# A change to a kernel

A Trainium2 kernel in raw Bass. Each change is traced through the code before it is run; then its result is given, and at the end why.

## The inputs

From the reference program:

~~~python
kernel_name = 'mk_flamingo_gated_d2_seqx_r8_73eee4'
~~~

The reference program's inputs, by name, type and shape:

~~~text
x: float32 [4, 256, 512]
ctx_4096: float32 [4, 64, 512]
mask_1x1xSxS2_ff0: float32 [1, 1, 256, 64]
g_xattn: float32 [2]
g_ffn: float32 [2]
L0_xattn_Wq: float32 [512, 4096]
L0_xattn_Wk: float32 [512, 512]
L0_xattn_Wv: float32 [512, 512]
L0_xattn_Wo: float32 [4096, 512]
L0_ffn_Wg: float32 [1376, 512]
L0_ffn_Wu: float32 [1376, 512]
L0_ffn_Wd: float32 [512, 1376]
L0_ffn_ag: float32 [1376]
L0_ffn_au: float32 [1376]
L0_ffn_ad: float32 [512]
L1_xattn_q_proj_w: float32 [4096, 512]
L1_xattn_k_proj_w: float32 [1024, 512]
L1_xattn_v_proj_w: float32 [1024, 512]
L1_xattn_o_proj_w: float32 [512, 4096]
L1_xattn_q_norm_w: float32 [128]
L1_xattn_k_norm_w: float32 [128]
L1_ffn_W_gate: float16 [1792, 512]
L1_ffn_W_up: float16 [1792, 512]
L1_ffn_W_down: float16 [512, 1792]
~~~

## The kernel

This version passes the check below. Parts that the changes do not touch are left out, as marked.

~~~python
from contextlib import ExitStack
import concourse.bass as bass
from concourse import mybir
F32 = mybir.dt.float32
F32R = mybir.dt.float32r
F16 = mybir.dt.float16
ALU = mybir.AluOpType
ACT = mybir.ActivationFunctionType
AX_X = mybir.AxisListType.X
P = 128
BATCH, SEQ, DM = 4, 256, 512
CTX = 64
HD = 128
HEADS = 32
KV0, KV1 = 4, 8
KC = DM // P
NT = BATCH * SEQ // P
TB = SEQ // P
# ... lines 19 to 24 left out
UNITS0 = PAIRS0 * BATCH
# ... lines 26 to 31 left out
def flamingo_two_layers(nc, x, ctxT, mask, g_xattn, g_ffn, wq0, wk0, wv0, wo0, wg0T, wu0T, wd0T,
                        ag, au, ad, wq1T, wk1T, wv1T, wo1T, qnorm, knorm, wg1T, wu1T, wd1T, out):
    ctx = ExitStack()
    def sem(name):
        return ctx.enter_context(nc.semaphore(name))
    def sb(stack, name, shape, dt=F32):
        return stack.enter_context(nc.sbuf_tensor(name, shape, dt))
    def f32(ap):
        return ap.bitcast(F32)
    with ctx:
        x_sb = sb(ctx, "x_sb", [P, NT, DM])
        xT_hi = sb(ctx, "xT_hi", [P, KC, NT * P], F32R)
        xT_lo = sb(ctx, "xT_lo", [P, KC, NT * P], F32R)
        cT_hi = sb(ctx, "cT_hi", [P, KC, BATCH * CTX], F32R)
        cT_lo = sb(ctx, "cT_lo", [P, KC, BATCH * CTX], F32R)
        ident = sb(ctx, "ident", [P, P])
        stage = sb(ctx, "stage", [P, RING, CHUNK])
        kv_stage = sb(ctx, "kv_stage", [P, 2, KC, HD])
        ln_out = sb(ctx, "ln_out", [P, 4, DM])
        ln_stats = sb(ctx, "ln_stats", [P, NT, 6])
# ... lines 52 to 59 stand in the diff
        qn_w = sb(ctx, "qn_w", [P, 1])
        kn_w = sb(ctx, "kn_w", [P, 1])
        kscale = sb(ctx, "kscale", [P, 1])
        ag_sb = sb(ctx, "ag_sb", [P, NF0])
        au_sb = sb(ctx, "au_sb", [P, NF0])
        ad_row = sb(ctx, "ad_row", [P, DM])
        tgad = sb(ctx, "tgad", [P, DM])
        r0 = ExitStack()
        wq_hi = sb(r0, "wq_hi", [P, 2, KC, 2 * HD], F32R)
# ... lines 69 to 108 left out
                t["scaled"] = sb(r, "scaled", [P, 2, DM])
# ... lines 110 to 112 left out
        ffn_t = [ffn_buffers(0, ("hi", "lo")), ffn_buffers(1, ("hi",), behind=2 * VW + K1 + 3 * Q1 + 4 * L1)]
# ... lines 114 to 145 left out
        sum1 = sb(r1, "sum1", [P, TB * GH1])
        rinv1 = sb(r1, "rinv1", [P, TB * GH1])
        r1.close()
        def bank(name):
            return ctx.enter_context(nc.psum_tensor(name, [P, 512], F32))
        bank_ss = ctx.enter_context(nc.psum_tensor("bank_s", [P, 3, 512], F32))
        bank_s = [bank_ss[:, 0, :], bank_ss[:, 1, :]]
        bank_t = [bank("bank_t0"), bank("bank_t1"), bank("bank_t2")]
# ... lines 154 to 161 stand in the diff
        s_ctx = sem("ctx_loaded")
        s_small = sem("small_loaded")
        s_kvst = sem("kv_stage_loaded")
        s_out = sem("out_stored")
        s_ident = sem("ident_ready")
        s_half = sem("neg_half_ready")
        s_tg = sem("tg_ready")
# ... lines 169 to 174 stand in the diff
        a_wkv_hi, a_wkv_lo = sem("a_wkv_hi"), sem("a_wkv_lo")
        a_q, a_qhi, a_qlo = sem("a_q"), sem("a_q_hi"), sem("a_q_lo")
        a_s, a_max, a_exp = sem("a_scores"), sem("a_max"), sem("a_exp")
        a_rec, a_gain, a_dup = sem("a_recip"), sem("a_gain"), sem("a_dup")
        a_t, a_thi, a_tlo = sem("a_pT"), sem("a_pT_hi"), sem("a_pT_lo")
# ... lines 180 to 184 left out
        F = [{k: sem(f"f{n}_{k}") for k in ("gu_hi", "wd_hi", "gate", "up", "silu", "h", "h_hi", "h_lo", "down",
# ... lines 186 to 192 left out
        b_s, b_cross, b_add, b_log, b_mask = sem("b_scores"), sem("b_q_k_lo"), sem("b_added"), sem("b_logit"), sem("b_masked")
# ... lines 194 to 234 left out
        NFS = (NF0, NF1)
# ... lines 236 to 254 left out
        for n, (dmas, _, _) in enumerate(stream):
            slot_sum[n % RING] += 16 * len(dmas)
            landed.append(slot_sum[n % RING])
        def chunk_wait(eng, k, per=0, it=0):
            eng.wait_ge(s_stage[k % RING], landed[k] + (it * (landed[k + per] - landed[k]) if per else 0))
        block = ctx.enter_context(nc.Block())
        def load_kv(sp, n):
            if 1 <= n <= KV0:
                sp.wait_ge(a_wkv_lo, n)
            elif n > KV0:
                sp.wait_ge(b_wkv_lo, n - KV0)
# ... lines 266 to 269 left out
        def _(sp):
            x_rows = x.rearrange("(t p) d -> t p d", p=P)
            for t in range(TB):
                sp.dma_start(x_sb[:, t, :], x_rows[t]).then_inc(s_x[t], 16)
            load_kv(sp, 0)
            sp.dma_start(prob[:, 0, :, 0:BATCH * CTX], ctxT.rearrange("(c p) n -> p c n", p=P)).then_inc(s_ctx, 16)
            for t in range(TB, NT):
                sp.dma_start(x_sb[:, t, :], x_rows[t]).then_inc(s_x[t], 16)
# ... lines 278 to 299 left out
                    sp.dma_start(dst, src).then_inc(s_stage[n % RING], 16)
            o_rows = out.rearrange("(t p) d -> t p d", p=P)
            for t in range(NT):
# ... lines 303 to 312 stand in the diff
            ve.wait_ge(l_mv, NT * k + 2 * b + 2)
            ve.tensor_scalar(ln_var[:, 2 * b:2 * b + 2], ln_mv[:, 2 * b:2 * b + 2, 1], EPS, None,
                             ALU.add).then_inc(l_var, 1)
        def po_ln(po, k, b):
# ... lines 317 to 322 stand in the diff
                ve.wait_ge(l_tr, NT * k + 2 * b - 2)
            for t in (2 * b, 2 * b + 1):
                ve.tensor_scalar(ln_out[:, t % 4, :], x_sb[:, t, :], ln_mv[:, t, 0:1], ln_rstd[:, t:t + 1],
                                 ALU.subtract, ALU.mult).then_inc(l_xn, 1)
        def pe_ln(pe, k, b, banks):
            for t in (2 * b, 2 * b + 1):
                pe.wait_ge(l_xn, NT * k + t + 1)
                for c in range(KC):
                    mm = pe.transpose(banks[t % 2][:, c * P:(c + 1) * P], ln_out[:, t % 4, c * P:(c + 1) * P], ident[:, :])
                mm.then_inc(l_tr, 1)
        def ac_ln(ac, k, b, banks):
            for t in (2 * b, 2 * b + 1):
                ac.wait_ge(l_tr, NT * k + t + 1)
                ac.activation(xT_hi[:, :, t * P:(t + 1) * P], banks[t % 2][:, :].rearrange("p (c n) -> p c n", c=KC),
                              ACT.Copy).then_inc(l_hi, 1)
        def ve_ln_lo(ve, k, b, banks):
            for t in (2 * b, 2 * b + 1):
                ve.wait_ge(l_hi, NT * k + t + 1)
# ... lines 341 to 349 stand in the diff
                   lambda eng, t: eng.wait_ge(b_acc, 1 + 2 * BATCH * KV1 - NT + t + 1))
        def project(pe, out_ap, lhs, rhs, chunks=range(KC), first=True, last=True):
            (l_h, l_l), (r_h, r_l) = lhs, rhs
            for c in chunks:
                passes = [(l_h, r_h), (l_h, r_l)] + ([(l_l, r_h)] if l_l else [])
                for n, (a, b) in enumerate(passes):
                    mm = pe.matmul(out_ap, a(c), b(c), start=first and c == chunks[0] and n == 0,
# ... lines 357 to 361 left out
        def pe_q(pe, g, blk, part):
            par, slot_, hh, half = (blk // 4) % 2, blk % 4, blk % 2, blk % 4 // 2
            if part == 0:
                if slot_ == 0:
                    pe.wait_ge(a_wq_lo, per_g(PAIRS0, g) + blk // 4 + 1)
                pe.wait_ge(a_qlo, per_g(UNITS0, g) + blk)
            mm = project(pe, bank_a[:, :],
# ... lines 369 to 371 left out
            if part == 1:
                mm.then_inc(a_q, 1)
        def pe_scores(pe, g, i, j):
            b, hh, c = i % 4, j // 2, j % 2
            s = (b // 2) * 2 + hh
            if c == 0:
                pe.wait_ge(a_qlo, per_g(UNITS0, g) + (i // 4) * 4 + s + 1)
# ... lines 379 to 382 left out
            pe.wait_ge(a_exp, per_g(4 * UNITS0, g) + 4 * i + j + 1)
            q0 = (b % 2) * SEQ + c * P
            for n, (q, kk) in enumerate(((qT_hi, k_hi), (qT_hi, k_lo), (qT_lo, k_hi))):
                mm = pe.matmul(bank_s[j % 2][:, 0:KVL0], q[:, s, q0:q0 + P], kk[:, b, :], start=n == 0, stop=n == 2)
            mm.then_inc(a_s, 1)
# ... lines 388 to 397 left out
        def pe_pT(pe, g, i, step, last):
            c = PT_ORDER[step]
            if step == 0:
                pe.wait_ge(a_dup, per_g(UNITS0, g) + i + 1)
                if i - 1 in VT_JOBS and not last:
                    pe.wait_ge(a_vTc, per_g(3, g) + 3 + VT_JOBS.index(i - 1) + 1)
                if i - 1 in K_JOBS and not last:
                    pe.wait_ge(a_klo, per_g(3, g) + 3 + K_JOBS.index(i - 1) + 1)
            if step == 1:
                if i - 1 in V_JOBS and not last:
                    pe.wait_ge(a_vlo, per_g(BATCH, g) + BATCH + V_JOBS.index(i - 1) + 1)
                if i == 0:
                    pe.wait_ge(a_vlo, per_g(BATCH, g) + BATCH)
            if step == 2:
                if last and i >= TAIL:
                    pe.wait_ge(a_qlo, KV0 * UNITS0)
                else:
                    pe.wait_ge(a_tlo, per_g(3 * UNITS0, g) + 3 * i + 1)
            for j in range(4):
                mm = pe.transpose(pT_bank_of(i, step, last)[:, j * P:(j + 1) * P], pT_chunk(i, j, c), ident[:, :])
            mm.then_inc(a_t, 1)
        def pe_pv(pe, g, i, last):
            b, done, bank = i % 4, per_g(3 * UNITS0, g) + 3 * i, pv_bank_of(i, last)
# ... lines 421 to 424 left out
            for c in range(2):
# ... lines 426 to 429 left out
                mm = pe.matmul(bank[:, :], v_hi[:, b, c], pT_lo[:, c], start=False, stop=c == 1)
            mm.then_inc(a_pv, 1)
        def pe_wo(pe, g, i, hh):
            par = (i // 4) % 2
# ... lines 434 to 437 left out
            for c in range(TB):
                pe.wait_ge(a_acc, per_g(4 * UNITS0, g) + 4 * i + 2 * hh + c + 1)
                q0 = hh * SEQ + c * P
                for n, (o, w) in enumerate(((oT_hi, wo_hi), (oT_hi, wo_lo), (oT_lo, wo_hi))):
                    mm = pe.matmul(wo_bank[c][:, :], o[:, q0:q0 + P], w[:, par, hh, :], start=n == 0, stop=n == 2)
# ... lines 443 to 458 left out
        def pe_v(pe, bank, b):
            for q in range(NCH0):
                mm = pe.transpose(bank[:, q * P:(q + 1) * P], vT[:, b, q, :], ident[:, :])
            mm.then_inc(a_v, 1)
# ... lines 463 to 490 left out
        def pe_tail0(pe, g):
            for i in (12, 13):
# ... lines 493 to 495 left out
                pe_pT(pe, g, i + 1, 0, True)
                pe_wo(pe, g, i, 0)
                pe_scores(pe, g, i + 2, 2)
                pe_scores(pe, g, i + 2, 3)
                pe_pT(pe, g, i + 1, 1, True)
# ... lines 501 to 519 stand in the diff
            pe.wait_ge(s_clo, 1)
            pe_k(pe, k_bank[2], 2)
            pe_ln(pe, 0, 1, ln0_banks[1])
            pe_vT(pe, vT_bank[2], 2)
            pe.wait_ge(l_lo, 4)
            pe_k(pe, k_bank[0], 0)
            pe_ln(pe, 0, 2, ln0_banks[0])
            pe_vT(pe, vT_bank[0], 0)
            pe_ln(pe, 0, 3, ln0_banks[1])
            pe.wait_ge(l_lo, NT)
# ... lines 530 to 560 left out
        def split_hi(ac, dst, src, done):
            ac.activation(dst, src, ACT.Copy).then_inc(done, 1)
# ... lines 563 to 574 left out
        def ac_exp(ac, g, i, j):
            ac.wait_ge(a_max, per_g(4 * UNITS0, g) + 4 * i + j + 1)
            if j == 0 and i >= 2:
                ac.wait_ge(a_t, per_g(3 * UNITS0, g) + 3 * (i - 1))
                ac.wait_ge(a_gain, per_g(UNITS0, g) + i - 1)
            ac.activation(prob[:, i % 2, j, 0:KVL0], bank_s[j % 2][:, 0:KVL0], ACT.Exp, bias=nmax[:, j:j + 1],
                          accum_out=rsum[:, i % 2, j:j + 1]).then_inc(a_exp, 1)
# ... lines 582 to 612 left out
        def ac_pT(ac, g, i, step, last):
            ac.wait_ge(a_t, per_g(3 * UNITS0, g) + 3 * i + step + 1)
            ac.activation(pT_hi[:, PT_ORDER[step], :], pT_bank_of(i, step, last)[:, :], ACT.Copy).then_inc(a_thi, 1)
        def ac_o(ac, g, i, last):
            ac.wait_ge(a_pv, per_g(UNITS0, g) + i + 1)
# ... lines 618 to 646 left out
        def ac_tail0(ac, g):
            for i in (12, 13):
# ... lines 649 to 670 stand in the diff
                ac_v(ac, 0, b, v_bank[b % 2])
            ac_q(ac, 0, 1)
            ac_exp(ac, 0, 0, 0)
            ac_exp(ac, 0, 0, 1)
            ac_q(ac, 0, 2)
            ac_exp(ac, 0, 0, 2)
            ac_exp(ac, 0, 0, 3)
# ... lines 678 to 688 left out
        def ve_max(ve, g, i, j):
            ve.wait_ge(a_s, per_g(4 * UNITS0, g) + 4 * i + j + 1)
            ve.tensor_reduce(nmax[:, j:j + 1], bank_s[j % 2][:, 0:KVL0], AX_X, ALU.max, negate=True).then_inc(a_max, 1)
        def ve_gain(ve, g, i):
            ve.wait_ge(a_exp, per_g(4 * UNITS0, g) + 4 * i + 4 + 2)
            ve.reciprocal(rinv[:, :], rsum[:, i % 2, :]).then_inc(a_rec, 1)
            ve.wait_ge(a_rec, per_g(UNITS0, g) + i + 1)
            ve.tensor_scalar(gain[:, i % 2, :], rinv[:, :], tg[:, 0:1], None, ALU.mult).then_inc(a_gain, 1)
        def ve_q(ve, g, blk):
            ve.wait_ge(a_qhi, per_g(UNITS0, g) + blk + 1)
            ve.scalar_tensor_tensor(out=qT_lo[:, blk % 4, :], in0=bank_a[:, :], scalar=SCALE,
                                    in1=f32(qT_hi[:, blk % 4, :]), op0=ALU.mult, op1=ALU.subtract).then_inc(a_qlo, 1)
        def ve_k(ve, g, step, bank, n):
            ve.wait_ge(a_khi, per_g(3, g) + step + 1)
# ... lines 703 to 706 left out
        def ve_add0(ve, g, i, hh, c):
            t, j = TB * (i % 4) + c, 2 * hh + c
            ve.wait_ge(a_wo, per_g(4 * UNITS0, g) + 4 * i + j + 1)
            if j == 0:
                ve.wait_ge(a_gain, per_g(UNITS0, g) + i + 1)
            if hh == 1:
                ve.wait_ge(a_acc, per_g(4 * UNITS0, g) + 4 * i + c + 1 + 2)
            ve.scalar_tensor_tensor(out=x_sb[:, t, :], in0=wo_bank[c][:, :], scalar=gain[:, i % 2, j:j + 1],
                                    in1=x_sb[:, t, :], op0=ALU.mult, op1=ALU.add).then_inc(a_acc, 1)
        def ve_pT(ve, g, i, step, last):
            c, bank = PT_ORDER[step], pT_bank_of(i, step, last)
            ve.wait_ge(a_thi, per_g(3 * UNITS0, g) + 3 * i + step + 1)
            if c < 2:
                ve.tensor_tensor(pT_lo[:, c, :], bank[:, :], f32(pT_hi[:, c, :]), ALU.subtract).then_inc(a_tlo, 1)
            else:
                ve.tensor_tensor(pT_hi[CTX:P, c, :], bank[CTX:P, :], f32(pT_hi[CTX:P, c, :]),
                                 ALU.subtract).then_inc(a_tlo, 1)
        def ve_o(ve, g, i, last):
            ve.wait_ge(a_ohi, per_g(UNITS0, g) + i + 1)
            ve.tensor_tensor(oT_lo[:, :], pv_bank_of(i, last)[:, :], f32(oT_hi[:, :]), ALU.subtract).then_inc(a_olo, 1)
        def ve_unit0(ve, g, i, last):
# ... lines 728 to 739 left out
            if last and i == TAIL - 1:
                for step in range(3):
                    ve_pT(ve, g, i + 1, step, last)
# ... lines 743 to 745 left out
                if i in V_JOBS:
                    ve_v(ve, g + 1, V_JOBS.index(i), v_bank[0])
# ... lines 748 to 788 stand in the diff
            for b in range(BATCH):
                ve_v(ve, 0, b, v_bank[b % 2])
# ... lines 791 to 807 left out
        def split_lo(po, dst, src, hi, done):
            po.tensor_tensor(dst, src, f32(hi), ALU.subtract).then_inc(done, 1)
# ... lines 810 to 820 left out
        def po_dup(po, g, i):
            po.wait_ge(a_exp, per_g(4 * UNITS0, g) + 4 * i + 4 + 2)
            po.tensor_tensor(prob[:, i % 2, :, KVL0:NCH0 * P], prob[:, i % 2, :, SEQ:KVL0],
                             ones[:, 0:1].rearrange("p (j n) -> p j n", n=1).broadcast_to([P, 4, CTX]),
                             ALU.mult).then_inc(a_dup, 1)
# ... lines 826 to 832 left out
            if not last and i == 4:
                po_wkv(po, wkv_hi, wkv_lo, a_wkv_hi, a_wkv_lo, g + 2)
# ... lines 835 to 844 stand in the diff
            with po.Fori(0, KV0 - 1) as g:
                for i in range(UNITS0):
                    po_unit0(po, g, i, False)
            for i in range(TAIL):
                po_unit0(po, KV0 - 1, i, True)
            po_tail0(po, KV0 - 1)
        def steps(eng, nf, step):
            for half in range(2):
# ... lines 853 to 859 left out
                for m in range(first + 2 * rounds + 3, end):
                    step(m, m, 0, 0)
        def ffn_ln(n, ms):
            for k, b, at in [(2 * n + 1, 2, 0)] + [(2, 0, NFS[0])] * (n == 0):
# ... lines 864 to 866 left out
        def pe_gu(pe, n, m, ms):
            t, s = ffn_t[n], F[n]
# ... lines 869 to 880 stand in the diff
            pe.wait_ge(s["h_lo"], m + 1)
            pe.wait_ge(s["wd_lo" if n == 0 else "wd_hi"], m + 1)
            passes = [("h_hi", "wd_hi"), ("h_lo", "wd_hi")] + ([("h_hi", "wd_lo")] if n == 0 else [])
            for q in range(4):
# ... lines 885 to 910 stand in the diff
                if finish:
                    pe.wait_ge(l_lo, NT * finish[0] + 2 * finish[1] + 2)
            steps(pe, NFS[n], step)
        def ac_gu(ac, n, m, ms, it, per):
            t, s = ffn_t[n], F[n]
            k = ffn_at[n]["gu", ms]
            chunk_wait(ac, k, per, it)
            if ms >= 2:
                ac.wait_ge(s["up"], m - 1)
            ac.activation(t["gu_hi"][:, ms % 2], gu_view(slot(k) if n == 0 else slot16(k)),
                          ACT.Copy).then_inc(s["gu_hi"], 1)
# ... lines 922 to 933 left out
        def ac_silu(ac, n, m, ms):
            t, s = ffn_t[n], F[n]
# ... lines 936 to 942 stand in the diff
            total = 2 * NFS[n]
            x_done(ac)
            ac_wd(ac, n, 0, 0, 0, 0)
            ac_silu(ac, n, 0, 0)
            ac_gu(ac, n, 2, 2, 0, 0)
            ac_wd(ac, n, 1, 1, 0, 0)
# ... lines 949 to 955 stand in the diff
                    ac_gu(ac, n, m + 3, ms + 3, it, per)
                if ms + 2 < total:
# ... lines 958 to 967 left out
            steps(ac, NFS[n], step)
        def ve_h(ve, n, m, ms):
            t, s = ffn_t[n], F[n]
            half, par = ms // NFS[n], ms % 2
# ... lines 972 to 982 stand in the diff
        def ve_ffn_x(ve, n, half):
            t, s = ffn_t[n], F[n]
            for q in range(4):
                tile = 4 * half + q
                ve.wait_ge(s["acc"], tile + 1)
# ... lines 988 to 1000 stand in the diff
            ve_h(ve, n, 0, 0)
            after_first(ve)
# ... lines 1003 to 1009 stand in the diff
                    ve_ln_stats(ve, k, b, lambda t: x_after[k](ve, t))
                for k, b in begin:
                    ve_ln_norm(ve, k, b)
                if ms % nf == nf - 1:
                    ve_ffn_x(ve, n, ms // nf)
            steps(ve, nf, step)
        def po_gu(po, m, ms):
            t, s = ffn_t[0], F[0]
            po.wait_ge(s["gu_hi"], m + 1)
# ... lines 1019 to 1024 left out
        def po_ffn(po, n):
# ... lines 1026 to 1030 left out
            def step(m, ms, it, per):
# ... lines 1032 to 1044 left out
                begin, _ = ffn_ln(n, ms)
# ... lines 1046 to 1060 left out
        def pe_q1(pe, jj, i, part):
# ... lines 1062 to 1064 left out
            for hh in range(2):
                mm = project(pe, (bank_a, bank_b)[part][:, hh * SEQ:(hh + 1) * SEQ],
# ... lines 1067 to 1078 left out
        def pe_s1(pe, jj, i, part, first=False):
            n = 2 * nth(jj, i) + part
            if not first:
                pe.wait_ge(b_add, n)
            if part == 0 and i % BATCH == 0:
                pe.wait_ge(b_klo, group(jj, i) + 1)
            pe.wait_ge(b_qlo, n + 1)
            pe.wait_ge(b_q2, n + 1)
            for h in (2 * part, 2 * part + 1):
                for c in range(TB):
                    for lo, q in enumerate((q1T_hi, q1T_lo)):
                        mm = pe.matmul(s1_block(i, h, c), q[:, h, c * P:(c + 1) * P], kq_moving(i, h, c, lo),
                                       start=lo == 0, stop=lo == 1)
            mm.then_inc(b_s, 1)
        p1T_even = (p1T_hi, p1T_lo)
        p1T_odd = tuple(t[:, :, :, :].rearrange("p w c n -> p w (c n)")[:, :, 0:SEQ] for t in (wk1_hi, wk1_lo))
        def pe_p1T(pe, jj, i, last):
# ... lines 1096 to 1102 left out
            for hp in range(2):
                for c in range(TB):
                    at = c * GH1 + 2 * hp
                    mm = pe.transpose(t1_bank[:, (hp * TB + c) * P:(hp * TB + c + 1) * P],
                                      prob1n[:, at:at + 2, :].rearrange("p a n -> p (a n)"), ident[:, :])
            mm.then_inc(b_t, 1)
        def pe_vw(pe, jj, n, h, first=False):
# ... lines 1110 to 1117 left out
            for k, (a, w) in enumerate(((v[0], wo1_hi), (v[0], wo1_lo), (v[1], wo1_hi))):
                mm = pe.matmul(w1_bank[:, :], a, w[:, h, :], start=k == 0, stop=k == 2)
            mm.then_inc(b_w, 1)
        def pe_o1(pe, jj, i, c, buf=p1T_even):
# ... lines 1122 to 1126 left out
            for hp in range(2):
                for k, (p, w) in enumerate(((buf[0], vw_hi), (buf[0], vw_lo), (buf[1], vw_hi))):
                    mm = pe.matmul(o1_bank[:, :], p[:, hp, c * P:(c + 1) * P], w[:, i // 2 % 2, i % 2, hp, :],
                                   start=hp == 0 and k == 0, stop=hp == 1 and k == 2)
            mm.then_inc(b_o, 1)
        def pe_krow(pe, pair, bank):
            pe.wait_ge(b_wkv_lo, 2 * pair + 1)
            for c in range(2):
                mm = project(pe, bank[:, c * 2 * HD:(c + 1) * 2 * HD],
# ... lines 1136 to 1143 left out
        def pe_kT(pe, pair, parity, bank):
            pe.wait_ge(b_kn, pair + 1)
            for c in range(2):
                mm = pe.transpose(bank[:, c * P:(c + 1) * P], k_row[:, c, parity, :], ident[:, :])
            mm.then_inc(b_kT, 1)
# ... lines 1149 to 1172 left out
        def pe_tail1(pe, jj):
            pe_p1T(pe, jj, 4, True)
            pe_s1(pe, jj, 6, 0)
# ... lines 1176 to 1178 left out
            pe_s1(pe, jj, 6, 1)
            pe_vw(pe, jj, 3, 1)
            pe_q1(pe, jj, 7, 1)
            pe_s1(pe, jj, 7, 0)
# ... lines 1183 to 1200 stand in the diff
            pe.wait_ge(b_acc, 1 + 2 * BATCH * KV1)
        def pe_attn1(pe):
            pe.wait_ge(F[0]["h"], 2 * NF0 + 2)
            pe_krow(pe, 0, kv1_bank)
            pe_v1(pe, 0, 0, bank_s[0])
            pe_q1(pe, 0, 0, 0)
            pe.wait_ge(F[0]["x"], NT)
# ... lines 1208 to 1219 left out
            pe.wait_ge(l_lo, 2 * NT + 6)
# ... lines 1221 to 1227 left out
            pe.wait_ge(l_lo, 3 * NT)
# ... lines 1229 to 1234 left out
        def ac_q1(ac, jj, i, part):
# ... lines 1236 to 1239 left out
            ac.activation(q1T_2hi[:, 2 * part:2 * part + 2, :], f32(q1T_hi[:, 2 * part:2 * part + 2, :]), ACT.Copy,
                          scale=2.0).then_inc(b_q2, 1)
        def ac_p1T(ac, jj, i, buf=p1T_even):
# ... lines 1243 to 1248 left out
        def ac_vw(ac, jj, n, h):
            ac.wait_ge(b_w, jj * 16 + n * 4 + h + 1)
            for rows, (a, b, c) in vw_halves(n, h):
                ac.activation(vw_hi[rows, a, b, c, :], w1_bank[rows, :], ACT.Copy).then_inc(b_whi, 1)
# ... lines 1253 to 1256 left out
        def ac_cross(ac, jj, i, part, first=False):
# ... lines 1258 to 1261 left out
        def ac_exp1(ac, jj, i, first=False):
# ... lines 1263 to 1339 left out
        def ac_tail1(ac, jj):
            ac_p1T(ac, jj, 4)
            ac_cross(ac, jj, 6, 0)
            ac_vw(ac, jj, 3, 0)
# ... lines 1344 to 1346 left out
            ac_vw(ac, jj, 3, 1)
            ac_q1(ac, jj, 7, 1)
            ac_cross(ac, jj, 7, 0)
# ... lines 1350 to 1362 stand in the diff
            ac_krow(ac, 0, kv1_bank)
            ac_v1(ac, 0, bank_s[0])
            ac.wait_ge(F[0]["x"], NT)
# ... lines 1366 to 1368 left out
            ac_kT(ac, 0, 1, bank_s[1])
            ac_vw(ac, 0, 0, 0)
# ... lines 1371 to 1398 left out
        def ve_p1T(ve, jj, i, buf=p1T_even):
            ve.wait_ge(b_thi, nth(jj, i) + 1)
            ve.tensor_tensor(buf[1][:, :, :], t1_bank[:, :].rearrange("p (h n) -> p h n", h=2), f32(buf[0][:, :, :]),
                             ALU.subtract).then_inc(b_tlo, 1)
        def ve_s1(ve, jj, i, part):
            n = 2 * nth(jj, i) + part + 1
            ve.wait_ge(b_cross, n)
            for h in (2 * part, 2 * part + 1):
                for c in range(TB):
                    gram = s1_block(i, h, c)[:, P:2 * P]
                    at = place1(h, i)
                    mm = ve.scalar_tensor_tensor(out=gram, in0=gram, scalar=1.0, in1=ident[:, :], op0=ALU.mult,
# ... lines 1411 to 1417 left out
        def ve_log_max(ve, jj, i):
            ve.wait_ge(b_mask, nth(jj, i) + 1)
            ve.tensor_reduce(mx1[:, :], logit[:, i % 2], AX_X, ALU.max).then_inc(b_max, 1)
# ... lines 1421 to 1426 left out
        def ve_vw(ve, jj, n, h):
            at = jj * 32 + n * 8 + 2 * h
            for half, (rows, (a, b, c)) in enumerate(vw_halves(n, h)):
                ve.wait_ge(b_whi, at + half + 1)
                ve.tensor_tensor(vw_lo[rows, a, b, c, :], w1_bank[rows, :], f32(vw_hi[rows, a, b, c, :]),
                                 ALU.subtract).then_inc(b_wlo, 1)
        def ve_add1(ve, jj, i, c):
            t = TB * (i % BATCH) + c
            ve.wait_ge(b_o, 2 * nth(jj, i) + c + 1)
            ve.scalar_tensor_tensor(out=x_sb[:, t, :], in0=o1_bank[:, :], scalar=tg[:, 1:2],
                                    in1=x_sb[:, t, :], op0=ALU.mult, op1=ALU.add).then_inc(b_acc, 1)
# ... lines 1438 to 1442 left out
        def ve_knorm(ve, pair):
            ve.wait_ge(b_krms, pair + 1)
            rows = k_row[:, :, :, :].rearrange("p c w n -> p (c w) n")
            ve.tensor_tensor(rows, rows, wide(k_rms[:, :], HD), ALU.mult).then_inc(b_kn, 1)
# ... lines 1447 to 1457 left out
        def ve_unit1(ve, jj, i, last):
# ... lines 1459 to 1482 left out
            if i == V1_UNITS[1] and not last:
                ve_v1(ve, 2 * jj + 2, t1_bank)
            ve_add1(ve, jj, i, 1)
# ... lines 1486 to 1491 stand in the diff
            ve_rec1(ve, jj, 5)
            ve_vw(ve, jj, 3, 0)
            ve_q1(ve, jj, 7, 0)
            ve_s1(ve, jj, 6, 1)
# ... lines 1496 to 1523 stand in the diff
                ve_add1(ve, jj, 7, c)
        def ve_attn1(ve):
            ve_kss(ve, 0)
            ve_ln_stats(ve, 2, 2, lambda t: x_after[2](ve, t))
            ve_v1(ve, 0, bank_s[0])
            ve_knorm(ve, 0)
            ve_q1(ve, 0, 0, 0)
            ve_ln_norm(ve, 2, 2)
# ... lines 1532 to 1558 left out
        def po_pow(po, out_ap, in_ap, done, wait, value):
            po.wait_ge(wait, value)
            po.tensor_tensor(out_ap, in_ap, neg_half[:, 0:in_ap.shape[1]], ALU.pow).then_inc(done, 1)
        def po_rms(po, jj, i):
            po_pow(po, q_rms[:, :], q_var[:, :], b_rms, b_var, nth(jj, i) + 1)
        def po_log_rms(po, jj, i):
            po.wait_ge(b_rms, nth(jj, i) + 1)
            po.wait_ge(b_add, 2 * nth(jj, i) + 2)
# ... lines 1567 to 1575 left out
        def po_norm1(po, jj, i, first=False):
# ... lines 1577 to 1579 left out
            po.tensor_tensor(prob1n[:, :, :], prob1[:, :, :], wide(rinv1[:, :], CTX), ALU.mult).then_inc(b_norm, 1)
# ... lines 1581 to 1615 left out
        def po_tail1(po, jj):
            po_log_sub(po, jj, 5)
            po_norm1(po, jj, 5)
            po_rms(po, jj, 6)
# ... lines 1620 to 1631 stand in the diff
            po_pow(po, k_rms[:, :], k_var[:, :], b_krms, b_kvar, 1)
            po_ln(po, 2, 2)
            po_ln(po, 2, 3)
# ... lines 1635 to 1642 left out
            with po.Fori(0, KV1 // 2 - 1) as jj:
                for i in range(UNITS1):
                    po_unit1(po, jj, i, False)
            for i in range(BATCH):
                po_unit1(po, KV1 // 2 - 1, i, True)
            po_tail1(po, KV1 // 2 - 1)
        @block.gpsimd
# ... lines 1650 to 1660 stand in the diff
            split_lo(po, cT_lo[:, :, :], prob[:, 0, :, 0:BATCH * CTX], cT_hi[:, :, :], s_clo)
            for b in range(1, BATCH):
                po_ln(po, 0, b)
            po.wait_ge(l_xn, NT)
# ... lines 1665 to 1672 left out
        def _(ac):
# ... lines 1674 to 1691 left out
            ac.activation(tg[:, :], gates[:, :], ACT.Tanh).then_inc(s_tg, 1)
# ... lines 1693 to 1697 left out
            ac_ffn(ac, 1, lambda eng: eng.wait_ge(b_wlo, 4 * BATCH * KV1))
        @block.vector
        def _(ve):
# ... lines 1701 to 1723 left out
            ve.tensor_scalar(tgad[:, :], ad_row[:, :], tg[:, 2:3], None, ALU.mult).then_inc(F[0]["tgad"], 1)
# ... lines 1725 to 1731 left out
        def _(pe):
# ... lines 1733 to 1773 left out
~~~

## The check

Each version is built for the chip and then run in the instruction-level simulator with its race detector on. The run must end, and the outputs must be finite and agree with the reference within bounds. A version can fail by a data race, a semaphore race, a deadlock, NaN or inf, wrong values, a read of memory that it has not written, or a refusal by the build. The simulator fills memory that was never written with NaN and refuses most reads of bytes that still belong to an earlier tile.

## Change 1, to the kernel above

~~~diff
--- before.py
+++ after.py
@@ -52,8 +52,10 @@
         ln_mv = sb(ctx, "ln_mv", [P, NT, 2])
         ln_var = sb(ctx, "ln_var", [P, NT])
         ln_rstd = sb(ctx, "ln_rstd", [P, NT])
+        ln_bias = sb(ctx, "ln_bias", [P, NT])
         neg_half = sb(ctx, "neg_half", [P, NT])
         ones = sb(ctx, "ones", [P, 1])
+        neg_one = sb(ctx, "neg_one", [P, 2])
         gates = sb(ctx, "gates", [P, 4])
         tg = sb(ctx, "tg", [P, 4])
         mask_sb = sb(ctx, "mask_sb", [P, TB, CTX])
@@ -154,8 +156,9 @@
         bank_o = bank_ss[:, 2, :]
         bank_a, bank_b = bank("bank_a"), bank("bank_b")
         t1_bank, w1_bank, o1_bank, kv1_bank = bank_t[0], bank_t[1], bank_t[2], bank_o
-        ffn_g, ffn_u = [bank_s[0], bank_s[1]], [bank_o, bank_a]
-        ffn_acc = [bank_t[0], bank_t[1], bank_t[2], bank_b]
+        ffn_g = [(bank_s[0], bank_s[1]), (bank_a, bank_s[0])]
+        ffn_u = [(bank_o, bank_a), (bank_b, bank_s[1])]
+        ffn_acc = [(*bank_t, bank_b), (*bank_t, bank_o)]
         pT_bank, wo_bank = [bank_t[0], bank_t[1], bank_t[0]], [bank_b, bank_t[2]]
         s_stage = [sem(f"stage_loaded{i}") for i in range(RING)]
         s_x = [sem(f"x_loaded{i}") for i in range(NT)]
@@ -169,6 +172,7 @@
         s_ksc = sem("kscale_ready")
         s_chi, s_clo = sem("ctx_hi"), sem("ctx_lo")
         l_stats, l_mv, l_var, l_rstd = sem("ln_stats_done"), sem("ln_mv_done"), sem("ln_var_done"), sem("ln_rstd_done")
+        l_nmean, l_bias = sem("ln_negated_mean_done"), sem("ln_bias_done")
         l_xn, l_tr, l_hi, l_lo = sem("ln_out_done"), sem("ln_transposed"), sem("ln_hi_done"), sem("ln_lo_done")
         a_wq_hi, a_wq_lo = sem("a_wq_hi"), sem("a_wq_lo")
         a_wo_hi, a_wo_lo = sem("a_wo_hi"), sem("a_wo_lo")
@@ -303,10 +307,14 @@
                 sp.wait_ge(F[1]["x"], t + 1)
                 sp.dma_start(o_rows[t], x_sb[:, t, :]).then_inc(s_out, 16)
             sp.wait_ge(s_out, 16 * NT)
+        def ve_ln_sums(ve, t, x_ready):
+            x_ready(t)
+            ve.bn_stats(ln_stats[:, t, :], x_sb[:, t, :]).then_inc(l_stats, 1)
         def ve_ln_stats(ve, k, b, x_ready):
             for t in (2 * b, 2 * b + 1):
-                x_ready(t)
-                ve.bn_stats(ln_stats[:, t, :], x_sb[:, t, :]).then_inc(l_stats, 1)
+                ve_ln_sums(ve, t, x_ready)
+            ve_ln_var(ve, k, b)
+        def ve_ln_var(ve, k, b):
             for t in (2 * b, 2 * b + 1):
                 ve.wait_ge(l_stats, NT * k + t + 1)
                 ve.bn_aggr(ln_mv[:, t, :], ln_stats[:, t, :]).then_inc(l_mv, 1)
@@ -317,6 +325,22 @@
             po.wait_ge(l_var, BATCH * k + b + 1)
             po.tensor_tensor(ln_rstd[:, 2 * b:2 * b + 2], ln_var[:, 2 * b:2 * b + 2], neg_half[:, 0:2],
                              ALU.pow).then_inc(l_rstd, 1)
+        def po_ln_bias(po, k, b, nmean_done):
+            po.wait_ge(l_var, BATCH * k + b + 1)
+            po.tensor_tensor(ln_bias[:, 2 * b:2 * b + 2], ln_mv[:, 2 * b:2 * b + 2, 0], neg_one[:, 0:2],
+                             ALU.mult).then_inc(l_nmean, 1)
+            po_ln(po, k, b)
+            po.wait_ge(l_nmean, nmean_done)
+            po.wait_ge(l_rstd, BATCH * k + b + 1)
+            po.tensor_tensor(ln_bias[:, 2 * b:2 * b + 2], ln_bias[:, 2 * b:2 * b + 2], ln_rstd[:, 2 * b:2 * b + 2],
+                             ALU.mult).then_inc(l_bias, 1)
+        def ac_ln_norm(ac, k, b, bias_done):
+            ac.wait_ge(l_bias, bias_done)
+            if b > 0:
+                ac.wait_ge(l_xn, NT * k + 2 * b)
+            for t in (2 * b, 2 * b + 1):
+                ac.activation(ln_out[:, t % 4, :], x_sb[:, t, :], ACT.Identity, bias=ln_bias[:, t:t + 1],
+                              scale=ln_rstd[:, t:t + 1]).then_inc(l_xn, 1)
         def ve_ln_norm(ve, k, b):
             ve.wait_ge(l_rstd, BATCH * k + b + 1)
             if BATCH * k + b >= 2:
@@ -341,9 +365,9 @@
                 ve.tensor_tensor(xT_lo[:, :, t * P:(t + 1) * P], banks[t % 2][:, :].rearrange("p (c n) -> p c n", c=KC),
                                  f32(xT_hi[:, :, t * P:(t + 1) * P]), ALU.subtract).then_inc(l_lo, 1)
         ln0_banks = ((bank_t[0], bank_t[1]), (bank_s[0], bank_s[1]))
-        ln1_banks = (bank_s[0], bank_s[1])
+        ln1_banks = ((bank_s[0], bank_s[1]), (bank_t[0], bank_t[1]))
         ln2_banks = (bank_t[0], bank_t[2])
-        ln3_banks = (bank_a, bank_b)
+        ln3_banks = ((bank_a, bank_b), (bank_o, bank_t[1]))
         x_after = (lambda eng, t: eng.wait_ge(s_x[t], 16),
                    lambda eng, t: eng.wait_ge(a_acc, 4 * (KV0 * UNITS0 - BATCH + t // TB) + TB + t % TB + 1 + 2),
                    lambda eng, t: eng.wait_ge(F[0]["x"], t + 1),
@@ -501,19 +525,23 @@
                 pe_pT(pe, g, i + 1, 2, True)
                 pe_wo(pe, g, i, 1)
             pe_pv(pe, g, 14, True)
-            pe_pT(pe, g, 15, 0, True)
+            for step in range(3):
+                pe_pT(pe, g, 15, step, True)
             pe_wo(pe, g, 14, 0)
             pe.wait_ge(a_exp, 4 * KV0 * UNITS0 + 2)
-            pe_ln(pe, 1, 0, ln1_banks)
-            pe_pT(pe, g, 15, 1, True)
-            pe_pT(pe, g, 15, 2, True)
-            pe.wait_ge(l_lo, NT + 2)
-            pe_ln(pe, 1, 1, ln1_banks)
+            pe_ln(pe, 1, 0, ln1_banks[0])
             pe_wo(pe, g, 14, 1)
             pe_pv(pe, g, 15, True)
         def pe_tail0_ffn(pe, g):
+            pe.wait_ge(l_hi, NT + 2)
+            pe_gu_half(pe, 0, 0, 0, 0, NT + 2)
             pe_wo(pe, g, 15, 0)
+            pe_gu_half(pe, 0, 1, 1, 0, NT + 2)
+            pe_ln(pe, 1, 1, ln1_banks[1])
             pe_wo(pe, g, 15, 1)
+            pe.wait_ge(l_hi, NT + 4)
+            pe_gu_half(pe, 0, 0, 0, SEQ, NT + 4)
+            pe_gu_half(pe, 0, 1, 1, SEQ, NT + 4)
         def pe_attn0(pe):
             pe_ln(pe, 0, 0, ln0_banks[0])
             pe.wait_ge(a_wkv_lo, 1)
@@ -649,22 +677,22 @@
                 ac_o(ac, g, i, True)
                 ac_exp(ac, g, i + 2, 0)
                 ac_exp(ac, g, i + 2, 1)
-                ac_pT(ac, g, i + 1, 0, True)
+                for step in range(3):
+                    ac_pT(ac, g, i + 1, step, True)
+                ac_exp(ac, g, i + 2, 2)
+                ac_exp(ac, g, i + 2, 3)
                 if i == 12:
                     ac.wait_ge(a_q, KV0 * UNITS0)
                     ac_gu(ac, 0, 0, 0, 0, 0)
-                ac_exp(ac, g, i + 2, 2)
-                ac_exp(ac, g, i + 2, 3)
-                ac_pT(ac, g, i + 1, 1, True)
-                ac_pT(ac, g, i + 1, 2, True)
+            ac_ln_norm(ac, 1, 0, 1)
             ac_o(ac, g, 14, True)
-            ac_pT(ac, g, 15, 0, True)
-            ac_ln(ac, 1, 0, ln1_banks)
-            ac_pT(ac, g, 15, 1, True)
-            ac_pT(ac, g, 15, 2, True)
-            ac_ln(ac, 1, 1, ln1_banks)
+            for step in range(3):
+                ac_pT(ac, g, 15, step, True)
+            ac_ln(ac, 1, 0, ln1_banks[0])
+            ac_gu(ac, 0, 1, 1, 0, 0)
             ac_o(ac, g, 15, True)
-            ac_gu(ac, 0, 1, 1, 0, 0)
+            ac_ln_norm(ac, 1, 1, 2)
+            ac_ln(ac, 1, 1, ln1_banks[1])
         def ac_attn0(ac):
             ac_q(ac, 0, 0)
             for b in range(BATCH):
@@ -748,41 +776,47 @@
             ve_add0(ve, g, i, 1, 0)
             ve_add0(ve, g, i, 1, 1)
         def ve_tail0(ve, g):
+            def x1(t):
+                x_after[1](ve, t)
             ve_gain(ve, g, 12)
             for i in (12, 13):
                 ve_o(ve, g, i, True)
                 ve_max(ve, g, i + 2, 0)
                 ve_max(ve, g, i + 2, 1)
+                if i == 13:
+                    ve_ln_sums(ve, 0, x1)
+                    ve_ln_sums(ve, 1, x1)
                 ve_pT(ve, g, i + 1, 0, True)
                 ve_add0(ve, g, i, 0, 0)
                 ve_add0(ve, g, i, 0, 1)
-                ve_gain(ve, g, i + 1)
                 ve_max(ve, g, i + 2, 2)
                 ve_max(ve, g, i + 2, 3)
                 ve_pT(ve, g, i + 1, 1, True)
                 ve_pT(ve, g, i + 1, 2, True)
+                ve_gain(ve, g, i + 1)
                 if i == 13:
-                    ve_ln_stats(ve, 1, 0, lambda t: x_after[1](ve, t))
+                    ve_ln_var(ve, 1, 0)
                 ve_add0(ve, g, i, 1, 0)
-                ve_add0(ve, g, i, 1, 1)
-            ve_ln_stats(ve, 1, 1, lambda t: x_after[1](ve, t))
+                if i == 12:
+                    ve_add0(ve, g, i, 1, 1)
             ve_o(ve, g, 14, True)
-            ve_ln_norm(ve, 1, 0)
+            ve_add0(ve, g, 13, 1, 1)
             ve_pT(ve, g, 15, 0, True)
             ve_add0(ve, g, 14, 0, 0)
             ve_add0(ve, g, 14, 0, 1)
-            ve_ln_lo(ve, 1, 0, ln1_banks)
-            ve_ln_norm(ve, 1, 1)
-            ve_gain(ve, g, 15)
             ve_pT(ve, g, 15, 1, True)
             ve_pT(ve, g, 15, 2, True)
-            ve_ln_lo(ve, 1, 1, ln1_banks)
+            ve_ln_lo(ve, 1, 0, ln1_banks[0])
             ve_add0(ve, g, 14, 1, 0)
             ve_add0(ve, g, 14, 1, 1)
+            ve_gain(ve, g, 15)
             ve_o(ve, g, 15, True)
-            for hh in range(2):
-                for c in range(TB):
-                    ve_add0(ve, g, 15, hh, c)
+            ve_ln_stats(ve, 1, 1, x1)
+            ve_add0(ve, g, 15, 0, 0)
+            ve_add0(ve, g, 15, 0, 1)
+            ve_ln_lo(ve, 1, 1, ln1_banks[1])
+            ve_add0(ve, g, 15, 1, 0)
+            ve_add0(ve, g, 15, 1, 1)
         def ve_attn0(ve):
             ve_k(ve, 0, 2, k_bank[1], 1)
             ve_q(ve, 0, 0)
@@ -835,10 +869,10 @@
         def po_tail0(po, g):
             po_dup(po, g, 14)
             po_gu(po, 0, 0)
+            po_ln_bias(po, 1, 0, 1)
             po_dup(po, g, 15)
-            po_ln(po, 1, 0)
-            po_ln(po, 1, 1)
             po_gu(po, 1, 1)
+            po_ln_bias(po, 1, 1, 2)
         def po_attn0(po):
             po_dup(po, 0, 0)
             po_dup(po, 0, 1)
@@ -869,12 +903,30 @@
             par, half = ms % 2, ms // NFS[n]
             pe.wait_ge(s["gu_lo" if n == 0 else "gu_hi"], m + 1)
             pe.wait_ge(s["h"], m + 1)
-            for w, banks, done in ((0, ffn_g, s["gate"]), (1, ffn_u, s["up"])):
+            for w, banks, done in ((0, ffn_g[n], s["gate"]), (1, ffn_u[n], s["up"])):
                 def part(name):
                     return (lambda c: t[name][:, par, w, c, :]) if name in t else None
                 project(pe, banks[par][:, :], (part("gu_hi"), part("gu_lo")),
                         (lambda c: xT_hi[:, c, half * 512:(half + 1) * 512],
                          lambda c: xT_lo[:, c, half * 512:(half + 1) * 512])).then_inc(done, 1)
+        def pe_gu_half(pe, n, m, ms, c0, lo_done):
+            t, s = ffn_t[n], F[n]
+            pe.wait_ge(s["gu_lo" if n == 0 else "gu_hi"], m + 1)
+            pe.wait_ge(s["h"], m + 1)
+            cols = slice(c0, c0 + SEQ)
+            w_hi = ["gu_hi"] + ["gu_lo"] * (n == 0)
+            for w, banks in ((0, ffn_g[n]), (1, ffn_u[n])):
+                for c in range(KC):
+                    for k, name in enumerate(w_hi):
+                        pe.matmul(banks[ms % 2][:, cols], t[name][:, ms % 2, w, c, :], xT_hi[:, c, cols],
+                                  start=c == 0 and k == 0, stop=False)
+            pe.wait_ge(l_lo, lo_done)
+            for w, banks, done in ((0, ffn_g[n], s["gate"]), (1, ffn_u[n], s["up"])):
+                for c in range(KC):
+                    mm = pe.matmul(banks[ms % 2][:, cols], t["gu_hi"][:, ms % 2, w, c, :], xT_lo[:, c, cols],
+                                   start=False, stop=c == KC - 1)
+                if c0:
+                    mm.then_inc(done, 1)
         def pe_down(pe, n, m, ms):
             nf, t, s = NFS[n], ffn_t[n], F[n]
             par, f, half = ms % 2, ms % nf, ms // nf
@@ -885,26 +937,21 @@
                 if f == 0 and half == 1:
                     pe.wait_ge(s["x"], q + 1)
                 for k, (h, w) in enumerate(passes):
-                    mm = pe.matmul(ffn_acc[q][:, :], t[h][:, par, q * P:(q + 1) * P], t[w][:, par, :],
+                    mm = pe.matmul(ffn_acc[n][q][:, :], t[h][:, par, q * P:(q + 1) * P], t[w][:, par, :],
                                    start=f == 0 and k == 0, stop=f == nf - 1 and k == len(passes) - 1)
                 if f == nf - 1:
                     mm.then_inc(s["acc"], 1)
             if f != nf - 1:
                 mm.then_inc(s["down"], 1)
-        def pe_ffn(pe, n, x_done, after_first=lambda eng: None):
-            k = 2 * n + 1
-            pe.wait_ge(l_lo, NT * k + NT // 2)
-            if n == 1:
-                pe.wait_ge(b_add, 2 * BATCH * KV1)
-            pe_gu(pe, n, 0, 0)
-            after_first(pe)
+        def pe_ffn(pe, n, x_done, begin):
+            begin(pe)
             def step(m, ms, it, per):
                 _, finish = ffn_ln(n, ms)
-                if ms + 1 < 2 * NFS[n]:
+                if 2 <= ms + 1 < 2 * NFS[n]:
                     pe_gu(pe, n, m + 1, ms + 1)
                 if finish:
                     pe.wait_ge(F[n]["h_lo"], m + 1)
-                    pe_ln(pe, *finish, (ffn_g[ms % 2], ffn_u[ms % 2]))
+                    pe_ln(pe, *finish, (ffn_g[n][ms % 2], ffn_u[n][ms % 2]))
                 if ms == 0:
                     x_done(pe)
                 pe_down(pe, n, m, ms)
@@ -936,7 +983,7 @@
             half = ms // NFS[n]
             ac.wait_ge(s["gate"], m + 1)
             scale = ag_sb[:, bass.ds(m - half * NFS[n], 1)] if n == 0 else 1.0
-            ac.activation(t["s"][:, ms % 2, :], ffn_g[ms % 2][:, :], ACT.Silu, scale=scale).then_inc(s["silu"], 1)
+            ac.activation(t["s"][:, ms % 2, :], ffn_g[n][ms % 2][:, :], ACT.Silu, scale=scale).then_inc(s["silu"], 1)
             ac.wait_ge(s["h"], m + 3)
             ac.activation(t["h_hi"][:, ms % 2, :], t["h"][:, ms % 2, :], ACT.Copy).then_inc(s["h_hi"], 1)
         def ac_ffn(ac, n, x_done):
@@ -949,7 +996,7 @@
             def step(m, ms, it, per):
                 _, finish = ffn_ln(n, ms)
                 if finish:
-                    ac_ln(ac, *finish, (ffn_g[ms % 2], ffn_u[ms % 2]))
+                    ac_ln(ac, *finish, (ffn_g[n][ms % 2], ffn_u[n][ms % 2]))
                 if ms + 1 < total:
                     ac_silu(ac, n, m + 1, ms + 1)
                 if ms + 3 < total:
@@ -972,11 +1019,11 @@
             ve.wait_ge(s["up"], m + 1)
             ve.wait_ge(s["silu"], m + 1)
             if n == 0:
-                ve.scalar_tensor_tensor(out=t["h"][:, par, :], in0=ffn_u[par][:, :],
+                ve.scalar_tensor_tensor(out=t["h"][:, par, :], in0=ffn_u[n][par][:, :],
                                         scalar=au_sb[:, bass.ds(m - half * NFS[n], 1)], in1=t["s"][:, par, :],
                                         op0=ALU.mult, op1=ALU.mult).then_inc(s["h"], 1)
             else:
-                ve.tensor_tensor(t["h"][:, par, :], ffn_u[par][:, :], t["s"][:, par, :], ALU.mult).then_inc(s["h"], 1)
+                ve.tensor_tensor(t["h"][:, par, :], ffn_u[n][par][:, :], t["s"][:, par, :], ALU.mult).then_inc(s["h"], 1)
             ve.wait_ge(s["h_hi"], m + 1)
             ve.tensor_tensor(t["h_lo"][:, par, :], t["h"][:, par, :], f32(t["h_hi"][:, par, :]),
                              ALU.subtract).then_inc(s["h_lo"], 1)
@@ -988,13 +1035,13 @@
                 if n == 0:
                     if tile >= 2:
                         ve.wait_ge(s["x"], tile - 1)
-                    ve.tensor_tensor(t["scaled"][:, q % 2, :], ffn_acc[q][:, :], tgad[:, :],
+                    ve.tensor_tensor(t["scaled"][:, q % 2, :], ffn_acc[n][q][:, :], tgad[:, :],
                                      ALU.mult).then_inc(s["scaled"], 1)
                     ve.wait_ge(s["scaled"], tile + 1)
                     ve.tensor_tensor(x_sb[:, tile, :], x_sb[:, tile, :], t["scaled"][:, q % 2, :],
                                      ALU.add).then_inc(s["x"], 1)
                 else:
-                    ve.scalar_tensor_tensor(out=x_sb[:, tile, :], in0=ffn_acc[q][:, :], scalar=tg[:, 3:4],
+                    ve.scalar_tensor_tensor(out=x_sb[:, tile, :], in0=ffn_acc[n][q][:, :], scalar=tg[:, 3:4],
                                             in1=x_sb[:, tile, :], op0=ALU.mult, op1=ALU.add).then_inc(s["x"], 1)
         def ve_ffn(ve, n, after_first=lambda eng: None):
             nf = NFS[n]
@@ -1003,7 +1050,7 @@
             def step(m, ms, it, per):
                 begin, finish = ffn_ln(n, ms)
                 if finish:
-                    ve_ln_lo(ve, *finish, (ffn_g[ms % 2], ffn_u[ms % 2]))
+                    ve_ln_lo(ve, *finish, (ffn_g[n][ms % 2], ffn_u[n][ms % 2]))
                 if ms + 1 < 2 * nf:
                     ve_h(ve, n, m + 1, ms + 1)
                 for k, b in begin:
@@ -1183,18 +1230,24 @@
             pe_p1T(pe, jj, 5, True)
             pe_o1(pe, jj, 4, 1)
             pe_vw(pe, jj, 3, 2)
-            pe_s1(pe, jj, 7, 1)
             pe_o1(pe, jj, 5, 0, p1T_odd)
             pe_vw(pe, jj, 3, 3)
             pe_o1(pe, jj, 5, 1, p1T_odd)
-            pe_ln(pe, 3, 0, ln3_banks)
+            pe_s1(pe, jj, 7, 1)
+        def pe_tail1_ffn(pe, jj):
+            pe_ln(pe, 3, 0, ln3_banks[0])
             pe_p1T(pe, jj, 6, True)
             pe_o1(pe, jj, 6, 0)
-            pe.wait_ge(l_lo, 3 * NT + 2)
-            pe_ln(pe, 3, 1, ln3_banks)
+            pe.wait_ge(l_hi, 3 * NT + 2)
+            pe_gu_half(pe, 1, 0, 0, 0, 3 * NT + 2)
             pe_o1(pe, jj, 6, 1)
-        def pe_tail1_ffn(pe, jj):
+            pe.wait_ge(b_add, 2 * BATCH * KV1)
+            pe_gu_half(pe, 1, 1, 1, 0, 3 * NT + 2)
+            pe_ln(pe, 3, 1, ln3_banks[1])
             pe_p1T(pe, jj, 7, True)
+            pe.wait_ge(l_hi, 3 * NT + 4)
+            pe_gu_half(pe, 1, 0, 0, SEQ, 3 * NT + 4)
+            pe_gu_half(pe, 1, 1, 1, SEQ, 3 * NT + 4)
         def pe_tail1_last(pe, jj):
             for c in range(TB):
                 pe_o1(pe, jj, 7, c, p1T_odd)
@@ -1350,13 +1403,15 @@
             ac_p1T(ac, jj, 5, p1T_odd)
             ac_vw(ac, jj, 3, 2)
             ac_exp1(ac, jj, 6)
+            ac_gu(ac, 1, 0, 0, 0, 0)
+            ac_ln_norm(ac, 3, 0, 3)
+            ac_vw(ac, jj, 3, 3)
+            ac_ln(ac, 3, 0, ln3_banks[0])
             ac_cross(ac, jj, 7, 1)
-            ac_gu(ac, 1, 0, 0, 0, 0)
-            ac_vw(ac, jj, 3, 3)
-            ac_ln(ac, 3, 0, ln3_banks)
             ac_p1T(ac, jj, 6)
             ac_gu(ac, 1, 1, 1, 0, 0)
-            ac_ln(ac, 3, 1, ln3_banks)
+            ac_ln_norm(ac, 3, 1, 4)
+            ac_ln(ac, 3, 1, ln3_banks[1])
             ac_exp1(ac, jj, 7)
             ac_p1T(ac, jj, 7, p1T_odd)
         def ac_attn1(ac):
@@ -1486,6 +1541,8 @@
             if ahead3:
                 ve_q1(ve, jj, i + 3, 1)
         def ve_tail1(ve, jj):
+            def x3(t):
+                x_after[3](ve, t)
             ve_log_max(ve, jj, 5)
             ve_p1T(ve, jj, 4)
             ve_s1(ve, jj, 6, 0)
@@ -1496,28 +1553,28 @@
             ve_add1(ve, jj, 4, 0)
             ve_vw(ve, jj, 3, 1)
             ve_q1(ve, jj, 7, 1)
+            ve_ln_sums(ve, 0, x3)
+            ve_p1T(ve, jj, 5, p1T_odd)
+            ve_add1(ve, jj, 4, 1)
+            ve_log_max(ve, jj, 6)
+            ve_ln_sums(ve, 1, x3)
+            ve_ln_var(ve, 3, 0)
+            ve_vw(ve, jj, 3, 2)
+            ve_add1(ve, jj, 5, 0)
             ve.wait_ge(b_var, nth(jj, 7))
             ve_s1(ve, jj, 7, 0)
-            ve_p1T(ve, jj, 5, p1T_odd)
-            ve_log_max(ve, jj, 6)
-            ve_add1(ve, jj, 4, 1)
-            ve_vw(ve, jj, 3, 2)
             ve_rec1(ve, jj, 6)
+            ve_vw(ve, jj, 3, 3)
+            ve_add1(ve, jj, 5, 1)
+            ve_ln_lo(ve, 3, 0, ln3_banks[0])
+            ve_p1T(ve, jj, 6)
             ve_s1(ve, jj, 7, 1)
-            ve_ln_stats(ve, 3, 0, lambda t: x_after[3](ve, t))
-            ve_add1(ve, jj, 5, 0)
-            ve_vw(ve, jj, 3, 3)
-            ve_ln_norm(ve, 3, 0)
-            ve_add1(ve, jj, 5, 1)
-            ve_ln_stats(ve, 3, 1, lambda t: x_after[3](ve, t))
-            ve_p1T(ve, jj, 6)
-            ve_ln_lo(ve, 3, 0, ln3_banks)
-            ve_ln_norm(ve, 3, 1)
+            ve_ln_stats(ve, 3, 1, x3)
+            ve_add1(ve, jj, 6, 0)
             ve_log_max(ve, jj, 7)
-            ve_add1(ve, jj, 6, 0)
-            ve_ln_lo(ve, 3, 1, ln3_banks)
+            ve_add1(ve, jj, 6, 1)
             ve_rec1(ve, jj, 7)
-            ve_add1(ve, jj, 6, 1)
+            ve_ln_lo(ve, 3, 1, ln3_banks[1])
             ve_p1T(ve, jj, 7, p1T_odd)
         def ve_tail1_last(ve, jj):
             for c in range(TB):
@@ -1620,12 +1677,12 @@
             po_log_rms(po, jj, 6)
             po_log_mask(po, jj, 6)
             po_log_sub(po, jj, 6)
+            po_ln_bias(po, 3, 0, 3)
             po_norm1(po, jj, 6)
             po_rms(po, jj, 7)
-            po_ln(po, 3, 0)
+            po_ln_bias(po, 3, 1, 4)
             po_log_rms(po, jj, 7)
             po_log_mask(po, jj, 7)
-            po_ln(po, 3, 1)
             po_log_sub(po, jj, 7)
             po_norm1(po, jj, 7)
         def po_attn1(po):
@@ -1650,11 +1707,12 @@
         def _(po):
             po.memset(neg_half[:, :], -0.5).then_inc(s_half, 1)
             po.memset(ones[:, :], 1.0).then_inc(s_half, 1)
+            po.memset(neg_one[:, :], -1.0).then_inc(s_half, 1)
             po.memset(ident[:, :], 0.0).then_inc(s_ident, 1)
             po.wait_ge(s_ident, 1)
             po.affine_select(out=ident[:, :], in_=ident[:, :], compare_op=ALU.not_equal, fill=1.0, base=0,
                              pattern=[[-1, P]], channel_multiplier=1).then_inc(s_ident, 1)
-            po.wait_ge(s_half, 2)
+            po.wait_ge(s_half, 3)
             po_ln(po, 0, 0)
             po_wkv(po, wkv_hi, wkv_lo, a_wkv_hi, a_wkv_lo, 1)
             po.wait_ge(s_chi, 1)
~~~

### Trace

1. Hunks in order, no judgement.
- New SBUF `ln_bias` [P,NT], `neg_one` [P,2]: about 40 bytes a partition.
- `ffn_g`, `ffn_u`, `ffn_acc` become per-layer. Layer 0: gate `(bank_s[0], bank_s[1])`, up `(bank_o, bank_a)`. Layer 1: gate `(bank_a, bank_s[0])`, up `(bank_b, bank_s[1])`, accumulators `(*bank_t, bank_o)`.
- New semaphores `l_nmean`, `l_bias`.
- `ve_ln_stats` splits into `ve_ln_sums` and `ve_ln_var`.
- New `po_ln_bias` and `ac_ln_norm`: normalisation as `Identity(x*rstd + bias)` on ScalarE.
- `ln1_banks`: pair 0 in `bank_s[0..1]`, pair 1 in `bank_t[0..1]`. `ln3_banks`: `(bank_a, bank_b)`, then `(bank_o, bank_t[1])`.
- Tails of layer 0 on PE, ACT, DVE, Pool reordered; the PE tail gains four `pe_gu_half` calls.
- `pe_gu` and its consumers take layer-indexed banks; `pe_gu_half` is new; `pe_ffn` loses its `l_lo` wait and its `b_add` wait.
- Tails of layer 1 reordered in the same style; the start gains a third `s_half` increment.

2. New operands. `neg_one` is written by `po.memset(neg_one[:, :], -1.0).then_inc(s_half, 1)` and Pool waits `s_half, 3` before any LN work, so it is written before `po_ln_bias`. All operands there are SBUF, legal for GpSimd. `ln_mv[:, 2*b:2*b+2, 0]` is [P,2], as are the others. In `ac_ln_norm` scale and bias are [P,1] SBUF pointers, which the Trainium skill's ScalarE page allows as per-partition operands. `x*rstd - mean*rstd` equals the old normalisation.

3. Do the LN counts agree? For k=1, b=0: `l_var` must reach 5, `l_nmean` 1, `l_rstd` 5; then `l_bias` becomes 1, matching `ac_ln_norm(ac, 1, 0, 1)`. k=1, b=1 gives 2; k=3 gives 3 and 4. All four call sites match. The in-place product on `ln_bias` follows waits on both `l_nmean` and `l_rstd`.
- ACT starts pair 1 after `l_xn` reaches NT+2. VectorE's normalisation for b=2 follows `ve_ln_lo(1,1)` in VectorE order, so its `l_xn` increments cannot stand in for ACT's t=2,3. No semaphore race there.

4. Deadlock in tail 0? Pool: `po_dup(14)`, `po_gu(0,0)` (needs ACT's `ac_gu` at i=12), `po_ln_bias(1,0)` (needs `ve_ln_var` in VectorE's i=13 trip), `po_dup(15)`. ACT then meets `ac_ln_norm(1,0)`, `ac_o(14)`, the three pT steps of 15. VectorE reads x tiles 0 and 1 after unit 12's adds, which it issued earlier. PE's `pe_pT(15,...)` needs `a_dup` for unit 15, free of anything later on PE. `po_gu(1,1)` needs `ac_gu(0,1,1)`, which ACT issues before `ac_o(15)`. No cycle appears in the printed lines.

5. Does the half-width group lose partial sums? On a bank, columns 0:256 receive all hi passes and lo passes before the columns 256:512 group starts. `start` on the second clears the bits of the whole bank, not data, as the PSUM page of the Trainium skill states. Nothing adds to columns 0:256 afterwards. In one half, gate and up lie in different banks, so both may be open. The `done` increment occurs only with `c0` nonzero, one per gate/up per m, so `gate` and `up` reach 1 and 2 as before.

6. Which banks does the first half write? `pe_gu_half(pe, 0, 0, 0, 0, NT + 2)` has `ms % 2` = 0: gate is `bank_s[0]`, columns 0:256; up is `bank_o`, columns 0:256. Who used `bank_s[0]` last? `pe_ln(pe, 1, 0, ln1_banks[0])`: t=0 goes to `bank_s[0]`, t=1 to `bank_s[1]`, all 512 columns. Two engines read it afterwards:
- ACT, in `ac_ln`, incrementing `l_hi`;
- VectorE, in `ve_ln_lo`: `ve.tensor_tensor(xT_lo[...], banks[t % 2][:, :]...` incrementing `l_lo`.

7. Is VectorE's read ordered before the PE write? PE's path from the transposes is: `pe_ln(1,0)`, `pe_wo(14,1)`, `pe_pv(15)`, `pe.wait_ge(l_hi, NT + 2)`, then inside the half `gu_lo >= 1`, `h >= 1`, and at once the matmuls with `start`. The `l_lo` wait stands only after all hi passes: `pe.wait_ge(l_lo, lo_done)`.
- `l_hi` covers ACT's read, not VectorE's; VectorE itself waits on `l_hi` before it begins, so tile 0's read begins on NT+1 and tile 1's on NT+2.
- `gu_lo` comes from Pool's `po_gu(0,0)`, long before. `h >= 1` is met by the two initial increments (the later `2 * NF0 + 2` and `m + 3` show them), since `ve_h` comes much later.

8. Can another wait supply the order by VectorE's program sequence? VectorE's tail runs `ve_pT(15,1)`, `ve_pT(15,2)`, `ve_ln_lo(1,0)`, `ve_add0(14,1,0)`, `ve_add0(14,1,1)`, gain, `ve_o(15)`. A PE wait on anything from `ve_add0(14,1,0)` onward would do.
- `pe_wo(14,1)` waits `a_acc` at base + 56 + 2 + c + 1. Given the two initial increments (the `+ 2` in `ve_add0`), that is `ve_add0(14,0,c)`, before `ve_ln_lo`.
- `pe_pv(15)` needs the pT splits of unit 15, also before it. Some of its wait lines (421 to 424) and those of `pe_wo` (434 to 437) are left out; the operands they guard need nothing later than `ve_pT(15,2)` and `ve_o(14)`. Only a pv bank needing a later add would change this.
- `pe_wo(15,0)`, which needs `ve_o(15)`, comes after the half.
So the printed lines give no order between VectorE's read of `bank_s[0]` and the PE's overwrite of its columns 0:256 on all partitions. The removed `pe.wait_ge(l_lo, NT + 2)` before the old second `pe_ln`, and `pe_ffn`'s `l_lo` wait, were what protected these banks.

9. Consequence. The same bank and quadrants are accessed by a TensorE write and a VectorE read. The PSUM page calls that a collision even at disjoint columns; here the bytes overlap too. Besides a race, `xT_lo` could be taken from gate partial sums.

10. `bank_o` in the same half: `ve_o(15)` reads `pv_bank_of(15, True)`, and the half is issued before any wait on that read. If that bank is `bank_o`, a second race exists; the definition is left out.

11. The next half, ms=1, uses `bank_s[1]` and `bank_a`. It follows the `l_lo >= NT+2` wait of the first half, so the LN read of `bank_s[1]` is finished. `bank_a` was last used for attention work ahead of it. The columns 256:512 halves also follow that wait. These close.

12. Tail 1 has the same shape: `pe_gu_half(pe, 1, 0, 0, 0, ...)` writes `bank_a` and `bank_b`, just used by `ln3_banks[0]`, after an `l_hi` wait. There VectorE runs `ve_ln_lo(3,0)` before `ve_p1T(6)`, and PE runs `pe_o1(6,0)`, which consumes that p1T split, before the half. Provided its left-out wait covers the low split it multiplies, this orders the reads. Tail 0 lacks such a link, because `ve_pT(15,2)` stands before `ve_ln_lo`.

13. Weighing: sums, counts and queue order hold. The fault met first is the overwrite of `bank_s[0]` by the layer-0 first half after `l_hi` only, unordered with `ve_ln_lo(1,0)`. The forecast is a data race, with remaining doubt only over the unseen waits in `pe_pv` and `pe_wo`.

Verdict before the run: it fails with a data race (chance of passing: 24 in 100).

### Result

The version failed with a data race.

~~~text
PsumBankConflict: PSUM bank conflict (core 0): PE WRITE(bank_s) and the earlier DVE READ(bank_s) both use PSUM bank 0, partitions 0-31, and nothing orders them: the earlier instruction is DVE instruction #1023 and engine PE is only synchronized with DVE instructions through #1022.
Prior Instruction I-4782 : DVE TensorTensor wait:S[ln_hi_done]>=9 out=[dt.float32r@xT_lo_set:[[4096, 128], [1024, 4], [1, 128]]] in=[dt.float32@bank_s_set:[[1536, 128], [1, 512]], dt.float32@xT_hi_set:[[4096, 128], [1024, 4], [1, 128]]] op=AluOpType.subtract  update:S[ln_lo_done]++1
Current Instruction I-9099 :  PE Matmult wait:S[f0_h]>=1 out=[dt.float32@bank_s_set:[[1536, 128], [1, 256]]] in=[dt.float32r@xT_hi_set:[[4096, 128], [1, 256]], dt.float32r@gu0_hi_set:[[2048, 128], [1, 128]]] start_tensor_calc=True stop_tensor_calc=False tile_size=(128, 128) tile_position=(0, 0) 
~~~

## Trying a fix

Steps 6 to 8 found this. DVE #1023 is tile 0's `ve_ln_lo(1,0)` (`ln_hi_done` >= 9), likely just behind `ve_pT(15,2)` as #1022; the PE write waits `f0_h` >= 1. PE needs `l_lo` NT + 1. Step 12's twin gets 3 * NT + 2.

~~~diff
--- before.py
+++ after.py
@@ -535,4 +535,5 @@
         def pe_tail0_ffn(pe, g):
             pe.wait_ge(l_hi, NT + 2)
+            pe.wait_ge(l_lo, NT + 1)
             pe_gu_half(pe, 0, 0, 0, 0, NT + 2)
             pe_wo(pe, g, 15, 0)
@@ -1240,4 +1241,5 @@
             pe_o1(pe, jj, 6, 0)
             pe.wait_ge(l_hi, 3 * NT + 2)
+            pe.wait_ge(l_lo, 3 * NT + 2)
             pe_gu_half(pe, 1, 0, 0, 0, 3 * NT + 2)
             pe_o1(pe, jj, 6, 1)
~~~

Tile 0's subtraction frees `bank_s[0]`; tile 1's reads `bank_s[1]`, which the first half leaves alone. VectorE reaches both awaited increments using only PE work issued earlier, so no cycle arises. The second wait is likely already implied by `pe_o1(6,0)`. The remaining risk is a hidden fault: `bank_o` may still hold unit 15's output, or an early layer-1 buffer write may overlap live data behind the left-out definitions. Chance of passing: 80 in 100.

The patched version passed the check.

The pass confirms that ordering PE behind tile 0's subtraction clears the reported conflict and that no other fault shows in the simulator; the patched version was not run on a chip. The patch cures the fault, giving up the overlap of the first hi passes with that subtraction. Issuing the up pair first and waiting just before the gate matmuls could keep more of it; that order was not run. The layer-1 wait was not tested alone, so its need is unproven.

## Why change 1 failed

The rule comes from the Trainium skill's PSUM page: a TensorE write and a VectorE read of one bank and quadrant, at the same time, collide, so something must order them.

In the passing kernel `pe.wait_ge(l_lo, NT + 2)` and the removed `pe_ffn` wait on `l_lo` protected the bank.

On a chip, harm could come too, if the two accesses met in time: collision error and wrong data, and the bytes themselves overlap.

The trace in hindsight. The forecast of a data race was right. Steps 7 and 8 decided it.

Step 8 rested partly on left-out waits in `pe_pv` and `pe_wo`; the message settles that they give no order. Step 10 rested on the unseen `pv_bank_of`: the patched version still writes `bank_o` in that half with no wait on `ve_o(15)`, which VectorE issues after the subtraction now waited for, so its pass means that second race is absent. Step 12 rested on a left-out wait in `pe_o1`; the failing run stopped earlier and the patched version adds a wait there, so the unpatched layer-1 order was never run to a verdict.

To carry over. When a change starts the next matmul group earlier in a bank that other engines read, check that every such read is ordered before PE's first write, for example by a wait on the reader's own semaphore or by a wait on a later compute instruction of the reading engine. Here `l_hi` covered ACT's read but `l_lo`, for VectorE's read, was waited only after the hi passes.
